# A change to a kernel

A Trainium2 kernel in raw Bass. Each change is traced through the code before it is run; then its result is given, and at the end why.

## The inputs

From the reference program:

~~~python
kernel_name = 'mk_gnn_resnorm_d2_gnn_r64_11d99d'
~~~

The reference program's inputs, by name, type and shape:

~~~text
x: float32 [50000, 256]
src: int32 [25000]
dst: int32 [25000]
edge_weight: float32 [25000]
node_vec: float32 [50000]
L0_gnn_W_mean: float32 [256, 256]
L0_gnn_b_mean: float32 [256]
L0_gnn_W_ego: float32 [256, 128]
L0_gnn_b_ego: float32 [128]
L0_gnn_W_nb: float32 [256, 128]
L0_gnn_b_nb: float32 [128]
L0_gnn_gate_weight: float32 []
L0_gnn_gate_bias: float32 []
L1_gnn_W1: float32 [4, 256, 256]
L1_gnn_b1: float32 [4, 256]
L1_gnn_W2: float32 [4, 256, 64]
L1_gnn_b2: float32 [4, 64]
L1_gnn_A1: float32 [4, 129, 129]
L1_gnn_ab1: float32 [4, 129]
L1_gnn_A2: float32 [4, 129, 1]
L1_gnn_ab2: float32 [4, 1]
~~~

## The kernel

This version passes the check below. Parts that the changes do not touch are left out, as marked.

~~~python
import numpy as np
import concourse.bass as bass
from concourse import mybir
from contextlib import ExitStack
F32, F32R, F16 = mybir.dt.float32, mybir.dt.float32r, mybir.dt.float16
BF16, I32 = mybir.dt.bfloat16, mybir.dt.int32
ALU, ACT = mybir.AluOpType, mybir.ActivationFunctionType
AX = mybir.AxisListType
P, D = 128, 256
HEADS, HID, FEAT = 4, 256, 64
ATT = 2 * FEAT + 1
EPS = 1e-5
HALF = 5
CHUNK = 4
class Steps:
    def __init__(self, eng, sem, base=0):
        self.eng, self.sem, self.base, self.n = eng, sem, base, 0
    def done(self, ins):
        ins.then_inc(self.sem, 1)
        self.n += 1
    def wait(self, back=0):
        self.eng.wait_ge(self.sem, self.base + (self.n - back))
# ... lines 23 to 34 left out
def skewed(eng, n, unroll, stages):
    def step(j, q):
        for fn, lag in stages:
            t = j * unroll + (q - lag)
            if not isinstance(t, int) or 0 <= t < n:
                fn(t, (q - lag) % unroll)
    rounds, left = n // unroll, n % unroll
    for j in range(min(2, rounds)):
        for q in range(unroll):
            step(j, q)
    if rounds > 2:
        with eng.Fori(2, rounds) as j:
            for q in range(unroll):
                step(j, q)
    for q in range(left + max(lag for _, lag in stages)):
        step(rounds, q)
def straight(n, unroll, stages):
    for k in range(n + max(lag for _, lag in stages)):
        for fn, lag in stages:
            if 0 <= k - lag < n:
                fn(k - lag, (k - lag) % unroll)
def after(t, k):
    return not isinstance(t, int) or t >= k
def row1(ap):
    return ap.unsqueeze(0)
def build(nc, x, src, dst, edge_weight, node_vec, W_mean, b_mean, W_ego, b_ego, W_nb, b_nb, gate_weight,
          gate_bias, W1, b1, W2, b2, A1, ab1, A2, ab2, out):
    N, E = x.shape[0], src.shape[0]
    NT = N // P
# ... lines 64 to 66 left out
    ET = EC + 1
# ... lines 68 to 70 left out
    with ExitStack() as ctx:
        def sb(n, s, d=F32):
            return ctx.enter_context(nc.sbuf_tensor(n, s, d))
        def sem(n):
            return ctx.enter_context(nc.semaphore(n))
        part = [ExitStack()]
        def tmp(n, s, d=F32):
            return part[0].enter_context(nc.sbuf_tensor(n, s, d))
# ... lines 79 to 81 left out
        bank = [ctx.enter_context(nc.psum_tensor(f"bank{i}", [P, 512], F32)) for i in range(8)]
        U = D + P
# ... lines 84 to 90 left out
        DIG = 256
        ident = sb("ident", [P, P])
        iota_d = sb("iota_d", [P, DIG], F16)
        iota_p = sb("iota_p", [P, 1])
        below = sb("below", [P, P])
        zero_row = sb("zero_row", [P, U])
        NB = 512
        AB = HEADS * ATT
        bias_all = sb("bias_all", [P, NB])
# ... lines 100 to 105 left out
        eps_c = sb("eps_c", [P, 1])
        b1c = sb("b1c", [P, 2 * HEADS])
# ... lines 108 to 113 left out
        ab2b = sb("ab2b", [P, HEADS])
# ... lines 115 to 120 left out
        head_end = sb("head_end", [P, ET])
        pad_neg = sb("pad_neg", [P, ET])
        head_n = sb("head_n", [P, 4])
# ... lines 124 to 133 stand in the diff
        row_r, row_nb = sb("row_r", [P, NT + 1]), sb("row_nb", [P, NT + 1])
        dig = sb("dig", [P, 2, ET])
        earlier16 = sb("earlier16", [P, P], F16)
        rest16 = sb("rest16", [P, P], F16)
        ones16 = sb("ones16", [P, P], F16)
        one_row = sb("one_row", [P, DIG])
        BASE = 1 << 15
        assert P * ET < BASE
        ident16 = sb("ident16", [P, P], F16)
# ... lines 143 to 153 left out
        CLEARS = 19
# ... lines 155 to 162 left out
        planes_ready, nibbles_counted, spread_ready, counted = (sem(n) for n in (
            "planes_ready nibbles_counted spread_ready counted").split())
        dve1 = sem("dve1")
        dve_at = [0]
        act1 = sem("act1")
        act_hop = sem("act_hop")
        pool_hop, dve_hop = sem("pool_hop"), sem("dve_hop")
        pc = [0]
        with nc.Block() as block:
            @block.sync
            def _(sp):
                n = [0]
                def load(dst_, src_):
                    sp.dma_start(dst_, src_).then_inc(in_sem, 16)
# ... lines 177 to 339 left out
        XB = 3
        X = [tmp(f"X{s}", [P, HALF, D]) for s in range(XB)]
        H = [tmp(f"H{s}", [P, HALF, U]) for s in range(2)]
        XR = 4
# ... lines 344 to 396 left out
        AC = 8
        acc = [tmp(f"acc{q}", [P, D]) for q in range(AC)]
        cn = [tmp(f"cn{q}", [P, U]) for q in range(RS)]
        AR = 4
# ... lines 401 to 416 left out
        NODE, PRODS = (1, 2, 3), (5, 6, 7)
# ... lines 418 to 427 left out
        with nc.Block() as block:
# ... lines 429 to 867 left out
            def _(pe):
                t_ = nc.tensor
                def turn(p):
                    if p:
                        pe.wait_ge(xt_copied, p)
                    for t in range(2 * p, min(2 * p + 2, NT + 1)):
                        h, k = t // HALF, t % HALF
                        if k == 0:
                            pe.wait_ge(x_in[h % XB], (h // XB + 1) * 16)
                        for c in range(2):
                            o = t % 2 * D + c * P
                            ins = t_.transpose(bank[0][:, o:o + P], X[h % XB][:, k, c * P:(c + 1) * P], ident[:, :])
                    ins.then_inc(xt_ready, 1)
# ... lines 881 to 955 left out
                def product_carry():
                    pe.wait_ge(turned_out, PAIRS + 1)
                    for c in range(2):
                        ins = t_.matmul(bank[6][:, 0:384], accT[0][:, 0, c * P:(c + 1) * P], w_nb[:, c, :],
# ... lines 960 to 981 left out
                for b in NODE:
                    ins = t_.matmul(bank[b][:, 0:384], ident[:, :], w_node[:, 0, :], start=True, stop=True)
# ... lines 984 to 989 left out
        US = ET // 2
# ... lines 991 to 993 left out
        u_x = [tmp(f"u_x{s}", [P, 4, D]) for s in range(2)]
        u_st = tmp("u_st", [P, 4, 6])
        u_mv = [tmp(f"u_mv{s}", [P, 4, 2]) for s in range(2)]
# ... lines 997 to 1004 stand in the diff
        w_most, w_least = tmp("w_most", [P, MB]), tmp("w_least", [P, MB])
        w_pow, w_up = tmp("w_pow", [P, MB], I32), tmp("w_up", [P, MB], I32)
        w_down = tmp("w_down", [P, MB])
        w_turned, up_ready, up_rows, rows_read, w1_scaled = (sem(n) for n in (
            "w1_turned w1_up_ready w1_up_rows w1_rows_read w1_scaled").split())
        hidT = [tmp(f"hidT{m}", [P, 512]) for m in range(8)]
# ... lines 1011 to 1016 left out
        h_in = [sem(f"h_in{s}") for s in range(2)]
        last_in, last_done = sem("last_in"), sem("last_done")
        OU, OLEFT = NT // OS, NT % OS
        assert OU == US - 1 and 0 < OLEFT < OS
        att = tmp("att", [P, AB])
        ajunk = tmp("ajunk", [P, AB])
        d_slot = tmp("d_slot", [P, 2, HEADS])
        u_full = sem("u_full")
# ... lines 1025 to 1036 stand in the diff
            @block.gpsimd
            def _(pool):
                g = nc.gpsimd
                def fetch(u, s):
                    if after(u, 2):
# ... lines 1042 to 1066 left out
                skewed(pool, US, 2, [(gate, 1), (fetch, 0)])
            @block.sync
            def _(sp):
                def keep_x(u, s):
# ... lines 1071 to 1076 stand in the diff
                                 feat[s][:, :, :]).then_inc(f_out[s], 16)
                def load_h(u, s):
                    if after(u, 2):
                        sp.wait_ge(o_done, u * OS - OS)
                    if isinstance(u, int) and u == OU:
                        sp.dma_start(h_row[s][:, 0:OLEFT, :], h_main[:, OU * OS:NT, 1, 0:D]).then_inc(h_in[s], 16)
                    else:
                        sp.dma_start(h_row[s][:, :, :], h_main[:, bass.ds(u * OS, OS), 1, 0:D]).then_inc(h_in[s], 16)
                def keep_o(u, s):
                    if isinstance(u, int) and u == OU:
                        sp.wait_ge(o_done, NT)
                        sp.dma_start(o_main[:, OU * OS:NT, :], o_row[s][:, 0:OLEFT, :]).then_inc(o_out[s], 16)
                    else:
# ... lines 1090 to 1096 stand in the diff
                    sp.wait_ge(o_out[s], US // 2 * 16)
                sp.wait_ge(last_done, 1)
                sp.dma_start(out[N - P:N], o_last[:, :]).then_inc(o_out[0], 16)
                sp.wait_ge(o_out[0], US // 2 * 16 + 16)
            @block.scalar
            def _(act):
                a = nc.scalar
                def root(u, s):
                    act.wait_ge(v_mv, u * 4 + 4)
                    a.activation(u_sd[:, :], u_mv[s][:, :, 1], ACT.Sqrt, bias=eps_c[:, 0:1]).then_inc(v_sd, 1)
# ... lines 1107 to 1130 stand in the diff
                    if after(u, 2):
                        act.wait_ge(a_ready, u * 2 - 2)
                        act.wait_ge(f_ready, u * 2 - 2)
                    for h in range(2):
                        a.activation(catT[s][:, k, h, :, :], bank[4 + k][:, h * 2 * P:(h + 1) * 2 * P]
                                     .rearrange("p (b e) -> p b e", b=2), ACT.Identity,
                                     bias=b2c[:, 2 * k + h:2 * k + h + 1]).then_inc(cat_ready, 1)
                def seed(u, b):
# ... lines 1139 to 1147 left out
                def seed_1(u, s):
# ... lines 1149 to 1151 left out
                def relu_2(u, s):
                    relu(u, 2)
                def relu_4(u, s):
                    relu(u, 4)
                def relu_6(u, s):
# ... lines 1157 to 1159 left out
                def features_1(u, s):
                    features(u, s, 1)
                def norm_o(u, s, k):
# ... lines 1163 to 1167 left out
                    if not left or k < OLEFT:
                        t = u * OS + k
                        a.activation(o_row[s][:, k, :], h_row[s][:, k, :], ACT.Identity, bias=row_nb[:, bass.ds(t, 1)],
                                     scale=row_r[:, bass.ds(t, 1)]).then_inc(o_done, 1)
# ... lines 1172 to 1175 left out
                def norm_o_2(u, s):
                    norm_o(u, s, 2)
                def norm_o_3(u, s):
                    norm_o(u, s, 3)
                act.wait_ge(last_in, 16)
# ... lines 1181 to 1189 stand in the diff
                def stat(u, s):
                    dve.wait_ge(u_gated, u + 1)
                    if after(u, 2):
                        dve.wait_ge(v_x, u * 4 - 4)
                    dve.sem_inc(dve_hop, 1)
# ... lines 1195 to 1203 left out
                def scale(u, s):
                    dve.wait_ge(v_sd, u + 1)
                    if after(u, 1):
                        dve.wait_ge(v_x, u * 4)
                    v.reciprocal(u_r[:, :], u_sd[:, :]).then_inc(v_r, 1)
                    dve.wait_ge(v_r, u + 1)
                    v.scalar_tensor_tensor(out=u_nb[:, :], in0=u_mv[s][:, :, 0], scalar=-1.0, in1=u_r[:, :],
# ... lines 1211 to 1224 stand in the diff
                        dve.wait_ge(f_out[s], (u - s) * 8)
                    at = FEAT + 32 * part
                    for e in range(4):
                        ins = v.transpose(feat[s][e * 32:(e + 1) * 32, :, :]
                                          .rearrange("p b (h f) -> p h b f", h=HEADS)[:, :, :, at - FEAT:at - FEAT + 32],
                                          catT[s][at:at + 32, :, :, :, e * 32:(e + 1) * 32]
                                          .rearrange("p k h b e -> p (k h) b e"))
                    ins.then_inc(f_ready, 1)
                def dots(u, s, b):
# ... lines 1234 to 1242 left out
                    for h in range(HEADS):
                        sl = slice(h * ATT, (h + 1) * ATT)
                        v.scalar_tensor_tensor(out=ajunk[:, sl], in0=att[:, sl], scalar=0.0, in1=a2b[:, sl],
                                               op0=ALU.max, op1=ALU.mult, accum_out=d_slot[:, b, h:h + 1])\
# ... lines 1247 to 1255 stand in the diff
                    relu(u, 3)
                def relu_5(u, s):
# ... lines 1258 to 1301 stand in the diff
                    dots(u, s, 1)
                st = Steps(dve, dve1, dve_at[0])
                def scale_w1():
# ... lines 1305 to 1329 left out
                    for i in range(2):
                        sl = slice(i * 512, (i + 1) * 512)
                        for c in range(2):
                            v.tensor_tensor(w1f[:, c, sl], w1f[:, c, sl], bank[i][:, :], ALU.mult)\
                                .then_inc(rows_read, 1)
                    dve.wait_ge(rows_read, 4)
                    st.done(v.tensor_copy(w1h[:, :, :], w1f[:, :, :]))
                    st.wait()
                    st.done(v.tensor_tensor(w1l[:, :, :], w1f[:, :, :], w1h[:, :, :], ALU.subtract))
# ... lines 1339 to 1373 stand in the diff
                def features(u, k):
                    if k == 0:
                        pe.wait_ge(act_hid, u * 4 + 4)
                        pe.wait_ge(dve_hid, u * 4 + 4)
                        if after(u, 1):
                            pe.wait_ge(cat_ready, u * 4)
                    for h in range(2):
                        for c in range(2):
                            m = 2 * (2 * k + h) + c
                            for side in range(2):
                                ins = t_.matmul(bank[4 + k][side * FEAT:(side + 1) * FEAT, h * 2 * P:(h + 1) * 2 * P],
# ... lines 1385 to 1387 left out
                def scores(u, s, b):
                    pe.wait_ge(cat_ready, u * 4 + 4)
                    pe.wait_ge(s_seeded, u * 4 + 2 * b + 2)
                    for k in range(2):
                        for h in range(2):
                            ins = t_.matmul(bank[6 + k][:, h * ATT:(h + 1) * ATT], catT[s][:, k, h, b, :],
# ... lines 1394 to 1406 left out
                def hidden_3_4(u, s):
                    hidden(u, s, 3)
                    hidden(u, s, 4)
                def hidden_5(u, s):
                    hidden(u, s, 5)
                def scores_1(u, s):
                    scores(u, s, 1)
                def hidden_6(u, s):
                    hidden(u, s, 6)
                def hidden_7(u, s):
                    hidden(u, s, 7)
                for k in range(2):
                    ins = t_.matmul(bank[6 + k][:, 0:AB // 2], ident[:, :], ab1b[:, 0:AB // 2], start=True, stop=True)
                ins.then_inc(opened_s, 1)
                for m in range(MB):
                    for c in range(2):
                        o = (2 * m + c) % 4 * P
                        ins = t_.transpose(bank[2 + m // 2][:, o:o + P], w1f[:, c, m * P:(m + 1) * P], ident[:, :])
                ins.then_inc(w_turned, 1)
                pe.wait_ge(up_ready, 1)
                for m in range(MB):
                    o = m % 4 * P
                    ins = t_.transpose(bank[m // 4][:, o:o + P],
# ... lines 1430 to 1493 stand in the diff
                def load(u, s):
                    if u >= RING:
                        sp.wait_ge(z_seeded, u - (RING - 1))
                        sp.wait_ge(val_ready, u - (RING - 1))
                    sp.dma_start(er[s][:, :, :], edge_tab[bass.ds(u * 2, 2)].rearrange("b p d -> p b d"))\
                        .then_inc(er_in[s], 16)
                straight(ET // 2, RING, [(load, 0)])
            @block.gpsimd
# ... lines 1502 to 1507 stand in the diff
                def put(t, q):
                    s = t // 2 % RING
                    pool.wait_ge(zo_ready, t + 1)
                    pool.sem_inc(pool_hop, 1)
                    g.indirect_dma_start(out=out, out_offset=bass.IndirectOffsetOnAxis(idx_s[:, t, 3:4], 0),
                                         in_=zo[s][:, q, :], in_offset=None, bounds_check=last,
# ... lines 1514 to 1516 left out
                g.indirect_dma_start(out=out, out_offset=bass.IndirectOffsetOnAxis(fix_i[:, 1:2], 0),
                                     in_=fix_o[:, :], in_offset=None, bounds_check=last, oob_is_err=False)\
                    .then_inc(fo_out, 16)
                for s in range(RING):
                    pool.wait_ge(zo_out[s], SLOTS[s] * 32 + IN0[s])
                pool.wait_ge(fo_out, 16)
# ... lines 1523 to 1531 stand in the diff
                        act.wait_ge(zo_ready, 2 * (u - RING) + 2)
                    elif u == 0:
                        act.wait_ge(z_opened, 1)
                    a.activation(bank[Z0 + s][:, :].rearrange("p (b d) -> p b d", b=2), er[s][:, :, 0:D], ACT.Copy)\
                        .then_inc(z_seeded, 1)
                def choose(u, s):
                    if after(u, 2):
                        act.wait_ge(head_used, u * 2 - 2)
                    for k in range(2):
# ... lines 1541 to 1549 stand in the diff
                        act.wait_ge(zo_out[s], u // RING * 32 + IN0[s])
                    for k in range(2):
# ... lines 1552 to 1558 stand in the diff
                a.activation(fix_o[:, :], fix_z[:, :], ACT.Identity, bias=fix_s[:, 3:4], scale=fix_s[:, 2:3])\
                    .then_inc(fo_ready, 1)
            @block.vector
            def _(dve):
                v = nc.vector
                st = Steps(dve, dve1, dve_at[0])
# ... lines 1565 to 1611 stand in the diff
                    dve.sem_inc(dve_hop, 1)
                    v.tensor_tensor(val[s][:, :, :].rearrange("p b (h f) -> p b h f", h=HEADS),
                                    er[s][:, :, D:2 * D].rearrange("p b (h f) -> p b h f", h=HEADS),
                                    wgt[:, bass.ds(u * 2, 2), :].unsqueeze(3).to_broadcast([P, 2, HEADS, FEAT]),
                                    ALU.mult).then_inc(val_ready, 1)
                def add(u, s):
                    dve.wait_ge(val_ready, u + 1)
# ... lines 1619 to 1627 left out
                def stat(u, s):
                    dve.wait_ge(z_ready, u + 1)
                    for k in range(2):
                        v.bn_stats(z_st[:, 2 * s + k, :], bank[Z0 + s][:, k * D:(k + 1) * D]).then_inc(zst, 1)
                def aggr(u, s):
                    dve.wait_ge(zst, u * 2 + 2)
# ... lines 1634 to 1639 stand in the diff
                        dve.wait_ge(zo_ready, 2 * (u - RING) + 2)
                    v.reciprocal(z_r[:, 2 * s:2 * s + 2], z_d[:, 2 * s:2 * s + 2]).then_inc(zr, 1)
                def shift(u, s):
                    dve.wait_ge(zr, u + 1)
                    v.scalar_tensor_tensor(out=z_b[:, 2 * s:2 * s + 2], in0=z_mv[:, 2 * s:2 * s + 2, 0], scalar=-1.0,
                                           in1=z_r[:, 2 * s:2 * s + 2], op0=ALU.mult, op1=ALU.mult).then_inc(znb, 1)
                def finish(u, s):
                    if u == ET // 2 - 1:
                        dve.wait_ge(agg_ready, ET)
                        v.tensor_tensor(tail[:, :].rearrange("p (h f) -> p h f", h=HEADS),
# ... lines 1650 to 1658 stand in the diff
                                        bank[0][:, 0:D].rearrange("p (h f) -> p h f", h=HEADS),
                                        fix_w[:, 2, :].unsqueeze(2).to_broadcast([P, HEADS, FEAT]), ALU.mult))
                st.wait()
                st.done(v.tensor_scalar(fix_w[:, 0, :], fix_w[:, 0, :], 1e-10, None, ALU.add))
# ... lines 1663 to 1678 left out
                st.done(v.reciprocal(fix_s[:, 2:3], fix_s[:, 1:2]))
                st.wait()
                v.scalar_tensor_tensor(out=fix_s[:, 3:4], in0=fix_mv[:, 0:1], scalar=-1.0, in1=fix_s[:, 2:3],
                                       op0=ALU.mult, op1=ALU.mult).then_inc(fnb, 1)
            @block.tensor
# ... lines 1684 to 1691 stand in the diff
                    pe.wait_ge(agg_ready, u * 2 + 2)
                    t_.matmul(bank[Z0 + s][:, :], ident[:, :], agg[s][:, :, :].rearrange("p b d -> p (b d)"),
                              start=False, stop=True, skip_group_check=True).then_inc(z_ready, 1)
# ... lines 1695 to 1729 left out
~~~

## The check

Each version is built for the chip and then run in the instruction-level simulator with its race detector on. The run must end, and the outputs must be finite and agree with the reference within bounds. A version can fail by a data race, a semaphore race, a deadlock, NaN or inf, wrong values, a read of memory that it has not written, or a refusal by the build. The simulator fills memory that was never written with NaN and refuses most reads of bytes that still belong to an earlier tile. The race detector takes semaphore waits and drains, with what follows from them, as order. Queue order serves between TensorE's matmuls and transposes, except in the row-tile case below; on another engine it does not order a compute instruction's write after an earlier compute instruction's read, whatever the distance. It also counts as data races, when nothing orders them, two engines on one PSUM bank and 32-partition quadrant, reads included; two matmuls from different row tiles of one tiling mode into one bank and quadrant; and two Pool instructions in which different Q7 cores both read or both write the same 16 partitions, the cores being counted from each operand's start partition. A wait on an engine's compute instruction covers its earlier compute instructions. Most reads of SBUF or PSUM bytes last written under another tensor's name are refused, padding included.

## Change 1, to the kernel above

~~~diff
--- before.py
+++ after.py
@@ -124,10 +124,6 @@
         fix_i = sb("fix_i", [P, 4], I32)
         earlier_same = sb("earlier_same", [P, P])
         score = sb("score", [P, ET, HEADS])
-        mx = sb("mx", [P, 2, HEADS])
-        mx_row = sb("mx_row", [P, 1])
-        mx_less = sb("mx_less", [P, HEADS])
-        table_try = sb("table_try", [P, 1])
         wgt = sb("wgt", [P, ET, HEADS])
         nv = sb("nv", [P, NT + 1])
         gates = sb("gates", [P, NT + 1, 3])
@@ -997,8 +993,11 @@
         u_sd = tmp("u_sd", [P, 4])
         u_r = tmp("u_r", [P, 4])
         u_nb = tmp("u_nb", [P, 4])
-        xh = [tmp(f"xh{s}", [P, 2, 512], F16) for s in range(2)]
-        xl = [tmp(f"xl{s}", [P, 2, 512], F16) for s in range(2)]
+        eh = [tmp(f"eh{s}", [P, 4 * D], F16) for s in range(2)]
+        el = tmp("el", [P, 4 * D], F16)
+        xh = [tmp(f"xh{s}", [P, 8, P], F16) for s in range(2)]
+        xl = [tmp(f"xl{s}", [P, 8, P], F16) for s in range(2)]
+        HB = (2, 3, 0, 1)
         MB = 2 * HEADS
         X_UP = float(1 << 11)
         TOP = 13
@@ -1025,12 +1024,10 @@
         u_in = [sem(f"u_in{s}") for s in range(2)]
         u_scaled, u_gated, u_sum = sem("u_scaled"), sem("u_gated"), sem("u_sum")
         opened_s, s_seeded = sem("scores_opened"), sem("scores_seeded")
-        names = ("v_stat v_mv v_sd v_r v_nb v_x t_ready t_high t_low w1_ready act_hid dve_hid w2_ready "
+        names = ("v_stat v_mv v_sd v_r v_nb v_x t_high t_low h_turned l_turned w1_ready act_hid dve_hid w2_ready "
                  "cat_ready f_ready a_ready at_read dots_done sc_done").split()
-        (v_stat, v_mv, v_sd, v_r, v_nb, v_x, t_ready, t_high, t_low, w1_ready, act_hid, dve_hid, w2_ready,
+        (v_stat, v_mv, v_sd, v_r, v_nb, v_x, t_high, t_low, h_turned, l_turned, w1_ready, act_hid, dve_hid, w2_ready,
          cat_ready, f_ready, a_ready, at_read, dots_done, sc_done) = (sem(n) for n in names)
-        mx_ready, mx_turned, mx_found, mx_spread = (sem(n) for n in (
-            "mx_ready mx_turned mx_found mx_spread").split())
         x_out = [sem(f"x_out{s}") for s in range(2)]
         f_out = [sem(f"f_out{s}") for s in range(2)]
         with nc.Block() as block:
@@ -1071,6 +1068,16 @@
                     sp.wait_ge(v_x, u * 4 + 4)
                     sp.dma_start(edge_tab[bass.ds(u * 2, 2), :, 0:D].rearrange("b p d -> p b d"),
                                  u_x[s][:, 0:2, :]).then_inc(x_out[s], 16)
+                def turn_h(u, s):
+                    sp.wait_ge(t_high, u + 1)
+                    if after(u, 2):
+                        sp.wait_ge(w1_ready, u * 8 - 8)
+                    sp.dma_start_transpose(xh[s][:, :, :], eh[s][:, :]).then_inc(h_turned, 16)
+                def turn_l(u, s):
+                    sp.wait_ge(t_low, u + 1)
+                    if after(u, 2):
+                        sp.wait_ge(w1_ready, u * 8 - 8)
+                    sp.dma_start_transpose(xl[s][:, :, :], el[:, :]).then_inc(l_turned, 16)
                 def keep_f(u, s):
                     sp.wait_ge(f_ready, u * 2 + 2)
                     sp.dma_start(edge_tab[bass.ds(u * 2, 2), :, D:2 * D].rearrange("b p d -> p b d"),
@@ -1090,7 +1097,7 @@
                         sp.wait_ge(o_done, u * OS + OS)
                         sp.dma_start(o_main[:, bass.ds(u * OS, OS), :], o_row[s][:, :, :]).then_inc(o_out[s], 16)
                 sp.dma_start(h_last[:, :], hc_tab[N - P:N, 1, 0:D]).then_inc(last_in, 16)
-                skewed(sp, US, 2, [(keep_f, 4), (keep_o, 4), (keep_x, 0), (load_h, 2)])
+                skewed(sp, US, 2, [(keep_o, 4), (turn_l, 1), (keep_f, 4), (keep_x, 0), (turn_h, 0), (load_h, 2)])
                 for s in range(2):
                     sp.wait_ge(x_out[s], US // 2 * 16)
                     sp.wait_ge(f_out[s], US // 2 * 16)
@@ -1107,24 +1114,24 @@
                 def norm(u, s):
                     act.wait_ge(v_nb, u + 1)
                     if after(u, 2):
-                        act.wait_ge(t_ready, u - 1)
+                        act.wait_ge(t_low, u - 1)
                         act.wait_ge(x_out[s], (u - s) * 8)
                     for k in range(4):
                         a.activation(u_x[s][:, k, :], u_h[s][:, k, :], ACT.Identity, bias=u_nb[:, k:k + 1],
                                      scale=u_r[:, k:k + 1]).then_inc(v_x, 1)
                 def high(u, s):
-                    act.wait_ge(t_ready, u + 1)
+                    act.wait_ge(v_x, u * 4 + 4)
                     if after(u, 2):
-                        act.wait_ge(w1_ready, u * 8 - 8)
-                    for c in range(2):
-                        a.activation(xh[s][:, c, :], bank[c][:, :], ACT.Copy, scale=X_UP).then_inc(t_high, 1)
+                        act.wait_ge(h_turned, u * 16 - 16)
+                    a.activation(eh[s][:, :], u_x[s][:, :, :].rearrange("p k d -> p (k d)"), ACT.Copy, scale=X_UP)\
+                        .then_inc(t_high, 1)
                 def relu(u, m):
                     act.wait_ge(w1_ready, u * 8 + (m + 1))
                     if m == 0 and isinstance(u, int) and u == 0:
                         act.wait_ge(w1_scaled, 1)
                     if m == 0 and after(u, 1):
                         act.wait_ge(w2_ready, u * 2)
-                    a.activation(hidT[m][:, :], bank[2 + m % 2][:, :], ACT.Relu, bias=b1c[:, m:m + 1])\
+                    a.activation(hidT[m][:, :], bank[HB[m % 4]][:, :], ACT.Relu, bias=b1c[:, m:m + 1])\
                         .then_inc(act_hid, 1)
                 def features(u, s, k):
                     act.wait_ge(w2_ready, u * 2 + (k + 1))
@@ -1181,9 +1188,8 @@
                 a.activation(o_last[:, :], h_last[:, :], ACT.Identity, bias=row_nb[:, NT:NT + 1],
                              scale=row_r[:, NT:NT + 1]).then_inc(last_done, 1)
                 skewed(act, US, 2, [(norm_o_0, 3), (norm_o_1, 3), (seed_0, 3), (features_0, 3), (relu_0, 2),
-                                    (features_1, 3), (root, 0), (relu_2, 2), (norm, 0), (relu_4, 2), (norm_o_2, 3),
-                                    (seed_1, 3), (high, 1), (norm_o_3, 3), (relu_6, 2)])
-                a.activation(table_try[:, :], zero_row[:, 0:1], ACT.Exp)
+                                    (features_1, 3), (root, 0), (relu_2, 2), (norm, 0), (relu_4, 2), (high, 0),
+                                    (norm_o_2, 3), (seed_1, 3), (norm_o_3, 3), (relu_6, 2)])
             @block.vector
             def _(dve):
                 v = nc.vector
@@ -1211,14 +1217,15 @@
                                            op0=ALU.mult, op1=ALU.mult).then_inc(v_nb, 1)
                 def relu(u, m):
                     dve.wait_ge(w1_ready, u * 8 + (m + 1))
-                    v.tensor_scalar(hidT[m][:, :], bank[2 + m % 2][:, :], b1c[:, m:m + 1], 0.0, ALU.add, ALU.max)\
+                    v.tensor_scalar(hidT[m][:, :], bank[HB[m % 4]][:, :], b1c[:, m:m + 1], 0.0, ALU.add, ALU.max)\
                         .then_inc(dve_hid, 1)
                 def low(u, s):
-                    for c in range(2):
-                        dve.wait_ge(t_high, u * 2 + (c + 1))
-                        v.scalar_tensor_tensor(out=xl[s][:, c, :], in0=bank[c][:, :], scalar=X_UP,
-                                               in1=xh[s][:, c, :], op0=ALU.mult, op1=ALU.subtract)\
-                            .then_inc(t_low, 1)
+                    dve.wait_ge(t_high, u + 1)
+                    if after(u, 1):
+                        dve.wait_ge(l_turned, u * 16)
+                    v.scalar_tensor_tensor(out=el[:, :], in0=u_x[s][:, :, :].rearrange("p k d -> p (k d)"),
+                                           scalar=X_UP, in1=eh[s][:, :], op0=ALU.mult, op1=ALU.subtract)\
+                        .then_inc(t_low, 1)
                 def turn_feat(u, s, part):
                     dve.wait_ge(cat_ready, u * 4 + 4)
                     if after(u, 2) and part == 0:
@@ -1247,9 +1254,7 @@
                             .then_inc(dots_done, 1)
                     if b:
                         dve.wait_ge(dots_done, u * 8 + 8)
-                        v.tensor_tensor(score[:, bass.ds(u * 2, 2), :], d_slot[:, :, :],
-                                        ab2b[:, :].unsqueeze(1).to_broadcast([P, 2, HEADS]), ALU.add)\
-                            .then_inc(sc_done, 1)
+                        v.tensor_copy(score[:, bass.ds(u * 2, 2), :], d_slot[:, :, :]).then_inc(sc_done, 1)
                 def relu_1(u, s):
                     relu(u, 1)
                 def relu_3(u, s):
@@ -1258,44 +1263,10 @@
                     relu(u, 5)
                 def relu_7(u, s):
                     relu(u, 7)
-                def last(u):
-                    return isinstance(u, int) and u == US - 1
                 def feat_0(u, s):
                     turn_feat(u, s, 0)
                 def feat_1(u, s):
-                    if not last(u):
-                        turn_feat(u, s, 1)
-                def last_feat(u, s):
-                    if last(u):
-                        turn_feat(u, s, 1)
-                MANY = ET - 8
-                def leak(lo, hi):
-                    dve.wait_ge(sc_done, hi // 2)
-                    st.done(v.scalar_tensor_tensor(out=score[:, lo:hi, :], in0=score[:, lo:hi, :], scalar=0.2,
-                                                   in1=score[:, lo:hi, :], op0=ALU.mult, op1=ALU.max))
-                def mask(lo, hi):
-                    st.wait()
-                    st.done(v.tensor_tensor(score[:, lo:hi, :], score[:, lo:hi, :], pad_neg[:, lo:hi].unsqueeze(2)
-                                            .to_broadcast([P, hi - lo, HEADS]), ALU.add))
-                def most(lo, hi, k):
-                    st.wait()
-                    st.done(v.tensor_reduce(mx[:, k, :], score[:, lo:hi, :].rearrange("p t h -> p h t"), AX.X,
-                                            ALU.max))
-                def most_so_far(u, s):
-                    if isinstance(u, int) and u >= US - 3:
-                        {US - 3: lambda: leak(0, MANY), US - 2: lambda: mask(0, MANY),
-                         US - 1: lambda: most(0, MANY, 0)}[u]()
-                def most_of_all():
-                    leak(MANY, ET)
-                    mask(MANY, ET)
-                    most(MANY, ET, 1)
-                    st.wait()
-                    v.tensor_tensor(mx[:, 0, :], mx[:, 0, :], mx[:, 1, :], ALU.max).then_inc(mx_ready, 1)
-                    dve.wait_ge(mx_turned, 1)
-                    v.tensor_reduce(mx_row[0:HEADS, :], bank[0][0:HEADS, 0:P], AX.X, ALU.max).then_inc(mx_found, 1)
-                    dve.wait_ge(mx_spread, 1)
-                    st.done(v.tensor_scalar(mx_less[:, :], bank[1][:, 0:HEADS], -1.0, None, ALU.mult))
-                    st.wait()
+                    turn_feat(u, s, 1)
                 def dots_0(u, s):
                     dots(u, s, 0)
                 def dots_1(u, s):
@@ -1339,35 +1310,26 @@
                     st.wait()
                     dve.sem_inc(w1_scaled, 1)
                 scale_w1()
-                skewed(dve, US, 2, [(stat, 0), (feat_1, 4), (relu_1, 2), (scale, 0), (most_so_far, 3), (feat_0, 3),
-                                    (relu_3, 2), (dots_0, 3), (last_feat, 3), (relu_5, 2), (low, 1), (dots_1, 3), (relu_7, 2)])
-                most_of_all()
+                skewed(dve, US, 2, [(stat, 0), (low, 1), (feat_1, 4), (relu_1, 2), (scale, 0), (feat_0, 3), (relu_3, 2),
+                                    (dots_0, 3), (relu_5, 2), (dots_1, 3), (relu_7, 2)])
                 dve_at[0] = st.base + st.n
             @block.tensor
             def _(pe):
                 t_ = nc.tensor
-                def turn(u, s):
-                    pe.wait_ge(v_x, u * 4 + 4)
-                    if after(u, 1):
-                        pe.wait_ge(t_low, u * 2)
-                    else:
-                        pe.wait_ge(rows_read, 4)
-                    for c in range(2):
-                        for k in range(4):
-                            ins = t_.transpose(bank[c][:, k * P:(k + 1) * P], u_x[s][:, k, c * P:(c + 1) * P],
-                                               ident[:, :])
-                    ins.then_inc(t_ready, 1)
                 def hidden(u, s, m):
                     if m == 0:
-                        pe.wait_ge(t_low, u * 2 + 2)
+                        pe.wait_ge(h_turned, u * 16 + 16)
                         if isinstance(u, int) and u == 0:
                             pe.wait_ge(w1_scaled, 1)
-                    if m > 1 or after(u, 1):
-                        pe.wait_ge(act_hid if m % 2 == 0 else dve_hid, u * 4 + m // 2)
+                    if m > 3 or after(u, 1):
+                        pe.wait_ge(act_hid if m % 2 == 0 else dve_hid, u * 4 + (m // 2 - 1))
                     n = 0
                     for w, xx in ((w1h, xh), (w1l, xh), (w1h, xl)):
+                        if m == 0 and xx is xl:
+                            pe.wait_ge(l_turned, u * 16 + 16)
                         for c in range(2):
-                            ins = t_.matmul(bank[2 + m % 2][:, :], w[:, c, m * P:(m + 1) * P], xx[s][:, c, :],
+                            ins = t_.matmul(bank[HB[m % 4]][:, :], w[:, c, m * P:(m + 1) * P],
+                                            xx[s][:, :, :].rearrange("p (k c) e -> p c k e", c=2)[:, c, :, :],
                                             start=n == 0, stop=n == 5)
                             n += 1
                     ins.then_inc(w1_ready, 1)
@@ -1430,64 +1392,44 @@
                                        w_up[:, m:m + 1].bitcast(F32).to_broadcast([P, P]), ident[:, :])
                 ins.then_inc(up_rows, 1)
                 skewed(pe, US, 2, [(hidden_0, 1), (features_0_1, 2), (hidden_1, 1), (hidden_2, 1), (scores_0, 2),
-                                   (hidden_3_4, 1), (turn, 0), (hidden_5, 1), (scores_1, 2), (hidden_6, 1),
-                                   (hidden_7, 1)])
-                pe.wait_ge(mx_ready, 1)
-                t_.transpose(bank[0][0:HEADS, 0:P], mx[:, 0, :], ident[:, :]).then_inc(mx_turned, 1)
-                pe.wait_ge(mx_found, 1)
-                t_.transpose(bank[1][:, 0:HEADS], mx_row[0:HEADS, 0:1].to_broadcast([HEADS, P]),
-                             ident[0:HEADS, 0:HEADS]).then_inc(mx_spread, 1)
+                                   (hidden_3_4, 1), (hidden_5, 1), (scores_1, 2), (hidden_6, 1), (hidden_7, 1)])
         give_back()
         RING = 6
         SLOTS = [len(range(s, ET // 2, RING)) for s in range(RING)]
         LASTS = (ET // 2 - 1) % RING
         Z0 = 2
+        raw = tmp("raw", [P, ET, HEADS])
         w_sum = tmp("w_sum", [P, ET, HEADS])
         back = tmp("back", [P, ET, HEADS])
         goes_back = tmp("goes_back", [P, ET])
         stops_back = tmp("stops_back", [P, ET])
         tail = tmp("tail", [P, D])
         w_end = tmp("w_end", [P, HEADS, ET])
-        WEIGHTS = (0, 12, 24, 40, 64, 96, 140, ET)
+        mx = tmp("mx", [P, HEADS])
+        mxa = tmp("mxa", [P, HEADS])
         er = [tmp(f"er{s}", [P, 2, 2 * D]) for s in range(RING)]
         val = [tmp(f"val{s}", [P, 2, D]) for s in range(RING)]
         agg = [tmp(f"agg{s}", [P, 2, D]) for s in range(RING)]
         zo = [tmp(f"zo{s}", [P, 2, D]) for s in range(RING)]
         pick = [tmp(f"pick{b}", [P, P]) for b in range(4)]
         z_st, z_mv = tmp("z_st", [P, 2 * RING, 6]), tmp("z_mv", [P, 2 * RING, 2])
-        z_d, z_r, z_b = (tmp(n, [P, 2 * RING]) for n in ("z_d", "z_r", "z_b"))
+        z_v, z_d, z_r, z_b = (tmp(n, [P, 2 * RING]) for n in ("z_v", "z_d", "z_r", "z_b"))
         fix_e, fix_z, fix_o = tmp("fix_e", [P, 2 * D]), tmp("fix_z", [P, D]), tmp("fix_o", [P, D])
         fix_st, fix_mv, fix_s = tmp("fix_st", [P, 6]), tmp("fix_mv", [P, 2]), tmp("fix_s", [P, 4])
         fix_w = tmp("fix_w", [P, 3, HEADS])
         fix_row = tmp("fix_row", [P, 1])
         fix_at = tmp("fix_at", [P, 1], I32)
-        (w_ready, den_ready, val_ready, agg_ready, pick_ready, head_used,
-         tail_ready, z_ready, zst, zmv, zsd, zr, znb, zo_ready, fix_x_in, at_ready, sums_ready,
+        (mx_ready, mxa_ready, sub_done, w_ready, den_ready, val_ready, agg_ready, pick_ready, head_used,
+         tail_ready, z_ready, zst, zmv, zvar, zsd, zr, znb, zo_ready, fix_x_in, at_ready, sums_ready,
          fvar, fsd, fnb, fo_ready, fo_out) = (sem(n) for n in (
-             "w_ready w_den_ready val_ready agg_ready pick_ready head_used "
-             "tail_ready z_ready z_stat z_aggr z_sd z_r z_nb zo_ready fix_x_in fix_at_ready sums_ready "
+             "mx_ready mxa_ready sub_done w_ready w_den_ready val_ready agg_ready pick_ready head_used "
+             "tail_ready z_ready z_stat z_aggr z_var z_sd z_r z_nb zo_ready fix_x_in fix_at_ready sums_ready "
              "fix_var fix_sd fix_nb fix_o_ready fix_o_out").split())
         er_in = [sem(f"er_in{s}") for s in range(RING)]
         z_opened, z_seeded = sem("z_opened"), sem("z_seeded")
         zo_out = cn_out[0:RING]
         IN0 = [(len(range(2 * q, ET, RS)) + len(range(2 * q + 1, ET, RS))) * 16 for q in range(RING)]
         pair_rows = edge_tab.rearrange("b p d -> (b p) d")
-        def ahead(t):
-            return -1 if t < RING else 0
-        def stat_lag(t):
-            return 1 if t < 8 else 2
-        def scale_lag(t):
-            return 2 if t < 8 else 3
-        def norm_lag(t):
-            return 2 if t < 8 else 3 if t < 40 else 4
-        def at_once(t):
-            return 0
-        def staged(n, ring, stages):
-            for k in range(-1, n + 5):
-                for fn, lag in stages:
-                    for t in range(max(0, k - 5), min(n, k + 2)):
-                        if t + lag(t) == k:
-                            fn(t, t % ring)
         with nc.Block() as block:
             @block.sync
             def _(sp):
@@ -1502,6 +1444,8 @@
             def _(pool):
                 g = nc.gpsimd
                 last = pool.to_reg(N - 1)
+                pool.wait_ge(mx_ready, 1)
+                g.partition_all_reduce(mxa[:, :], mx[:, :], P, bass.bass_isa.ReduceOp.max).then_inc(mxa_ready, 1)
                 pool.wait_ge(at_ready, 1)
                 g.indirect_dma_start(out=fix_e[:, :], out_offset=None, in_=pair_rows,
                                      in_offset=bass.IndirectOffsetOnAxis(fix_at[:, :], 0)).then_inc(fix_x_in, 16)
@@ -1523,9 +1467,8 @@
             @block.scalar
             def _(act):
                 a = nc.scalar
-                for h in range(HEADS):
-                    a.activation(wgt[:, :, h], score[:, :, h], ACT.Exp, bias=mx_less[:, h:h + 1]).then_inc(w_ready, 1)
-                a.activation(table_try[:, :], zero_row[:, 0:1], ACT.Sqrt)
+                act.wait_ge(sub_done, 1)
+                a.activation(wgt[:, :, :], raw[:, :, :], ACT.Exp).then_inc(w_ready, 1)
                 def seed(u, s):
                     act.wait_ge(er_in[s], u // RING * 16 + 16)
                     if u >= RING:
@@ -1541,9 +1484,8 @@
                         a.activation(pick[u % 2 * 2 + k][:, :], ident[:, :], ACT.Copy,
                                      scale=head_end[:, bass.ds(u * 2 + k, 1)]).then_inc(pick_ready, 1)
                 def root(u, s):
-                    act.wait_ge(zmv, 2 * u + 2)
-                    a.activation(z_d[:, 2 * s:2 * s + 2], z_mv[:, 2 * s:2 * s + 2, 1], ACT.Sqrt, bias=eps_c[:, 0:1])\
-                        .then_inc(zsd, 1)
+                    act.wait_ge(zvar, u + 1)
+                    a.activation(z_d[:, 2 * s:2 * s + 2], z_v[:, 2 * s:2 * s + 2], ACT.Sqrt).then_inc(zsd, 1)
                 def norm(u, s):
                     act.wait_ge(znb, u + 1)
                     if u >= RING:
@@ -1552,7 +1494,7 @@
                         q = 2 * s + k
                         a.activation(zo[s][:, k, :], bank[Z0 + s][:, k * D:(k + 1) * D], ACT.Identity,
                                      bias=z_b[:, q:q + 1], scale=z_r[:, q:q + 1]).then_inc(zo_ready, 1)
-                staged(ET // 2, RING, [(root, stat_lag), (seed, ahead), (choose, ahead), (norm, norm_lag)])
+                straight(ET // 2, RING, [(root, 3), (seed, 0), (choose, 0), (norm, 5)])
                 act.wait_ge(fvar, 1)
                 a.activation(fix_s[:, 1:2], fix_s[:, 0:1], ACT.Sqrt).then_inc(fsd, 1)
                 act.wait_ge(fnb, 1)
@@ -1565,47 +1507,48 @@
                 st.done(v.memset(goes_back[:, 0:1], 0.0))
                 st.done(v.tensor_copy(goes_back[:, 1:ET], same[:, ET - 1:0:-1]))
                 st.done(v.tensor_scalar(fix_row[:, :], head_n[:, 0:1], 1.0, 1.0, ALU.max, ALU.subtract))
+                for h in range(HEADS):
+                    st.done(v.tensor_scalar(score[:, :, h], score[:, :, h], ab2b[:, h:h + 1], None, ALU.add))
                 st.wait()
                 st.done(v.scalar_tensor_tensor(out=fix_at[:, :], in0=fix_row[:, :], scalar=float(P),
                                                in1=iota_p[:, :], op0=ALU.mult, op1=ALU.add))
+                st.done(v.scalar_tensor_tensor(out=raw[:, :, :], in0=score[:, :, :], scalar=0.2,
+                                               in1=score[:, :, :], op0=ALU.mult, op1=ALU.max))
                 st.done(v.tensor_scalar(stops_back[:, :], goes_back[:, :], -1.0, 1.0, ALU.mult, ALU.add))
                 st.wait()
                 dve.sem_inc(at_ready, 1)
+                st.done(v.tensor_tensor(raw[:, :, :], raw[:, :, :],
+                                        pad_neg[:, :].unsqueeze(2).to_broadcast([P, ET, HEADS]), ALU.add))
+                st.wait()
+                v.tensor_reduce(mx[:, :], raw[:, :, :].rearrange("p t h -> p h t"), AX.X, ALU.max)\
+                    .then_inc(mx_ready, 1)
+                dve.wait_ge(mxa_ready, 1)
                 for h in range(HEADS):
-                    dve.wait_ge(w_ready, h + 1)
+                    ins = v.tensor_scalar(raw[:, :, h], raw[:, :, h], mxa[:, h:h + 1], 0.0, ALU.subtract, ALU.min)
+                ins.then_inc(sub_done, 1)
+                dve.wait_ge(w_ready, 1)
+                for h in range(HEADS):
                     st.done(v.tensor_tensor_scan(w_sum[:, :, h], same[:, :], wgt[:, :, h], 0.0, ALU.mult, ALU.add))
                 st.wait()
                 st.done(v.tensor_tensor(back[:, :, :], w_sum[:, ::-1, :],
                                         stops_back[:, :].unsqueeze(2).to_broadcast([P, ET, HEADS]), ALU.mult))
-                st.done(v.memset(agg[RING - 1][:, 1, :], 0.0))
+                st.done(v.tensor_tensor(w_end[:, :, :], w_sum[:, :, :].rearrange("p t h -> p h t"),
+                                        head_end[:, :].unsqueeze(1).to_broadcast([P, HEADS, ET]), ALU.mult))
                 st.wait()
                 for h in range(HEADS):
                     st.done(v.tensor_tensor_scan(back[:, :, h], goes_back[:, :], back[:, :, h], 0.0, ALU.mult, ALU.add))
-                st.wait()
-                def divide(u, s):
-                    for lo, hi in zip(WEIGHTS, WEIGHTS[1:]):
-                        if 2 * u == max(lo - 2, 0):
-                            run = back[:, ET - hi:ET - lo, :]
-                            st.done(v.tensor_scalar(run, run, 1e-10, None, ALU.add))
-                            st.wait()
-                            st.done(v.reciprocal(run, run))
-                            st.wait()
-                            v.tensor_tensor(wgt[:, lo:hi, :], wgt[:, lo:hi, :], run[:, ::-1, :], ALU.mult)\
-                                .then_inc(den_ready, 1)
-                def head_totals(u, s):
-                    if u == 50:
-                        st.done(v.tensor_tensor(w_end[:, :, :], w_sum[:, :, :].rearrange("p t h -> p h t"),
-                                                head_end[:, :].unsqueeze(1).to_broadcast([P, HEADS, ET]), ALU.mult))
-                    if u == 56:
-                        st.wait()
-                        st.done(v.tensor_reduce(fix_w[:, 0, :], w_end[:, :, :], AX.X, ALU.add))
-                    if u == 62:
-                        st.wait()
-                        st.done(v.tensor_scalar(fix_w[:, 1, :], w_sum[:, ET - 1, :], 1e-10, None, ALU.add))
-                        st.done(v.tensor_scalar(fix_w[:, 2, :], fix_w[:, 0, :], 1e-10, None, ALU.add))
-                        st.wait()
+                st.done(v.tensor_reduce(fix_w[:, 0, :], w_end[:, :, :], AX.X, ALU.add))
+                st.done(v.memset(agg[RING - 1][:, 1, :], 0.0))
+                st.wait()
+                st.done(v.tensor_scalar(back[:, :, :], back[:, :, :], 1e-10, None, ALU.add))
+                st.done(v.tensor_scalar(fix_w[:, 1, :], w_sum[:, ET - 1, :], 1e-10, None, ALU.add))
+                st.done(v.tensor_scalar(fix_w[:, 2, :], fix_w[:, 0, :], 1e-10, None, ALU.add))
+                st.wait()
+                st.done(v.reciprocal(back[:, :, :], back[:, :, :]))
+                st.wait()
+                v.tensor_tensor(wgt[:, :, :], wgt[:, :, :], back[:, ::-1, :], ALU.mult).then_inc(den_ready, 1)
+                dve.wait_ge(den_ready, 1)
                 def weigh(u, s):
-                    dve.wait_ge(den_ready, len([lo for lo in WEIGHTS[:-1] if lo <= 2 * u]))
                     dve.wait_ge(er_in[s], u // RING * 16 + 16)
                     if u >= RING:
                         dve.wait_ge(agg_ready, 2 * (u - RING) + 2)
@@ -1634,6 +1577,10 @@
                     dve.sem_inc(dve_hop, 1)
                     for k in range(2):
                         v.bn_aggr(z_mv[:, 2 * s + k, :], z_st[:, 2 * s + k, :]).then_inc(zmv, 1)
+                def variance(u, s):
+                    dve.wait_ge(zmv, u * 2 + 2)
+                    v.tensor_scalar(z_v[:, 2 * s:2 * s + 2], z_mv[:, 2 * s:2 * s + 2, 1], EPS, None, ALU.add)\
+                        .then_inc(zvar, 1)
                 def scale(u, s):
                     dve.wait_ge(zsd, u + 1)
                     if u >= RING:
@@ -1650,9 +1597,8 @@
                                         agg[LASTS][:, 1, :].rearrange("p (h f) -> p h f", h=HEADS),
                                         fix_w[:, 1, :].unsqueeze(2).to_broadcast([P, HEADS, FEAT]), ALU.mult)\
                             .then_inc(tail_ready, 1)
-                staged(ET // 2, RING, [(divide, at_once), (stat, stat_lag), (weigh, at_once), (aggr, stat_lag),
-                                       (scale, scale_lag), (add, at_once), (finish, at_once), (shift, scale_lag),
-                                       (head_totals, at_once)])
+                straight(ET // 2, RING, [(stat, 3), (weigh, 0), (aggr, 3), (scale, 4), (add, 0), (finish, 0), (variance, 3),
+                                         (shift, 4)])
                 dve.wait_ge(sums_ready, 1)
                 st.done(v.tensor_tensor(fix_w[:, 0, :], bank[1][:, D:D + HEADS], fix_w[:, 0, :], ALU.add))
                 st.done(v.tensor_tensor(fix_z[:, :].rearrange("p (h f) -> p h f", h=HEADS),
@@ -1684,8 +1630,7 @@
             def _(pe):
                 t_ = nc.tensor
                 for s in range(RING):
-                    ins = t_.matmul(bank[Z0 + s][:, :], ident16[:, :],
-                                    iota_d[:, :].unsqueeze(1).to_broadcast([P, 2, DIG]), start=True, stop=True)
+                    ins = t_.matmul(bank[Z0 + s][:, :], ident[:, :], bias_all[:, :], start=True, stop=True)
                 ins.then_inc(z_opened, 1)
                 def join(u, s):
                     pe.wait_ge(z_seeded, u + 1)
~~~

### Trace

1. Hunks in order.
   - mx, mx_row, mx_less and table_try leave the long-lived SBUF set.
   - eh[2], el, and reshaped xh and xl (8 by P, F16) arrive, with HB=(2,3,0,1).
   - t_ready becomes h_turned and l_turned; the mx semaphores go.
   - SP gains turn_h at lag 0 and turn_l at lag 1.
   - ACT: norm waits t_low, high writes eh, relu reads bank HB[m%4].
   - DVE: low writes el, dots copies d_slot, and the early maximum goes.
   - PE: turn goes, and hidden has new waits and banks.
   - Last part: raw, mx, mxa, z_v, a Pool all-reduce, one Exp, one den_ready, `straight` schedules, and the opening matmul with bias_all.

2. Layout of the transposes. eh column k*256+c*128+p goes to block j=2k+c of xh, partition p. PE reads `"p (k c) e -> p c k e"`, so c selects the feature half and k the edge tile. The moving operand is 4*128=512 columns, one bank. The type is F16, the destination is SBUF, and the issuer is SP, all allowed by the Trainium skill's DMA page on transposes. Both kinds of transpose come from SP, so this is one stream. The shape closes.

3. Hidden banks. m=4 reuses bank 2 and waits act_hid >= 4u+1, which is relu_0. m=5 waits dve_hid >= 4u+1, m=6 waits 4u+2. For u=1, m=0 waits act_hid >= 3, which is relu_4 of tile 0, the last reader of bank 2. m=2 waits 4, relu_6, bank 0. For u=0, w1_scaled follows the reads of the scale rows in banks 0 and 1. No missing wait here.

4. Buffer reuse.
   - u_x[s]: norm(2) waits t_low >= 1; low(0) had waited t_high >= 1, so high(0) also finished reading. x_out covers the store.
   - eh[s]: high(2) waits h_turned >= 16, meant as turn_h(0); low(0) is covered by t_low.
   - el: low(1) waits l_turned >= 16, turn_l(0).
   - xh and xl: turn_h(2) and turn_l(2) wait w1_ready >= 8, all hidden(0).
   The intended slots are right provided each DMA count identifies its DMA.

5. Does l_turned identify its DMA? turn_l(1) waits t_low >= 2. low(1) waits l_turned >= 16 before it writes el. So turn_l(0) has its full 16 before turn_l(1) can issue, and in the middle, u=20, low(20) waits 320 first. One transfer at a time; this closes.

6. Does h_turned identify its DMA? The increment is `sp.dma_start_transpose(xh[s][:, :, :], eh[s][:, :]).then_inc(h_turned, 16)`. turn_h(0) issues at t_high >= 1. turn_h(1) needs only t_high >= 2 and has no w1_ready wait. high(1) waits v_x >= 8, and its h_turned wait is guarded by after(u, 2). norm(1) needs v_nb >= 2, from scale(1), which needs v_sd >= 2 and v_x >= 4.

7. Could another path hold turn_h(1) until turn_h(0) has landed? ACT in trip 1 runs root(1), norm(1), high(1); relu is at lag 2 and is absent. DVE in trip 1 runs stat(1), low(0), scale(1). low(0) waits t_high >= 1 only. SP in trip 1 runs turn_l(0), keep_x(1), turn_h(1); turn_l(0) waits t_low >= 1, and an issue on SP does not await the earlier DMA. Nothing consumes h_turned before turn_h(1). Both transposes can be in flight.

8. Middle trip, u=20. turn_h(20) waits w1_ready >= 152, hidden through tile 18. high(20) waits h_turned >= 304, turns through 18. relu_4(18) on ACT and relu_1(18) on DVE imply turn 18 again. turn_h(19) is required by hidden(19,0), whose w1_ready counts 153 and up are waited for by nobody before turn_h(20). So neither `w1_ready` nor `h_turned` orders turn 20 after turn 19, and the same holds at the last u.

9. What does the PE wait mean then? `pe.wait_ge(h_turned, u * 16 + 16)` for u=0 is 16. The increments of turn_h(0) and turn_h(1) both go to h_turned. The Trainium skill's DMA page on why a DMA increments by 16 says that two in-flight DMAs sharing one semaphore let early engine completions of the second fill the count of the first, and asks for one semaphore per in-flight slot. It also says completion is not FIFO per issuing engine. With two xh slots and one h_turned, the wait at 16 can be met by increments of either. The other two-slot DMA streams use indexed semaphores: u_in[s], x_out[s], f_out[s], h_in[s]. This is a semaphore race.

10. Deadlock in the loop? DVE trip k begins with low(k-1), needing high(k-1) and turn_l(k-2). SP issues turn_l(k-2) in trip k-1, behind turn_h(k-2), which needs only hidden(k-4). PE hidden_0(k-2) needs turn_l(k-2), then relus of trip k free its banks. keep_f(k-4) comes after turn_l(k-1) and needs feat_1(k-4), after low(k-1). No cycle appears.

11. Softmax part. raw is written after st.wait on the biased score; mx_ready, mxa_ready, sub_done and w_ready chain DVE, Pool, DVE and ACT. All operands are SBUF, legal for Pool. mxa is written by the all-reduce before its read. Subtracting the maximum over all partitions makes exponents at most 0, and 1e-10 guards the reciprocal. den_ready is waited for once.

12. Last loop. root(k-3) waits zvar k-2, produced at lag 3. seed(k) waits zo_ready 2(k-6)+2, and norm(k-6) ran in trip k-1. z_v slot reuse at distance 6 follows scale, which waited zsd. bias_all opens the banks, and ACT overwrites the values in seed. It closes from the printed lines. The SBUF total cannot be formed; eh and el add 6 KiB.

13. Weighing. Layout, bank rotation, slots and the softmax chain hold. The fault is the shared h_turned, present at turns 0 and 1 independent of values. Stale xh data would be its consequence, but the forecast is that the unordered increments against PE's wait at 16 are reported first, as a semaphore race. Some doubt remains over how strictly the detector treats DMAs of one queue.

Verdict before the run: it fails with a semaphore race (chance of passing: 24 in 100).

### Result

The version failed with a semaphore race.

~~~text
SemaphoreRace: SP (I-19002) increments semaphore 205:h_turned from 16 to 32 and is not ordered after PE (I-20149)'s wait for it >= 16, which can be met by SP (I-18996) (incremented it to 16) and also by this update: on hardware the wait may pass after either.
~~~

## Trying a fix

Steps 6 to 9 found this fault. SP I-18996 and I-19002 are successive `turn_h` transposes, raising semaphore 205, `h_turned`, to 16 and from 16 to 32; PE I-20149 is `hidden` waiting for 16. A repair must order each issue after its predecessor's landing; SP can wait there without another semaphore.

~~~diff
--- before.py
+++ after.py
@@ -1071,4 +1071,6 @@
                 def turn_h(u, s):
                     sp.wait_ge(t_high, u + 1)
+                    if after(u, 1):
+                        sp.wait_ge(h_turned, u * 16)
                     if after(u, 2):
                         sp.wait_ge(w1_ready, u * 8 - 8)
~~~

Before `turn_h(u)` issues, the u earlier transposes have given all u * 16 increments, so its own come after everything that PE's or ACT's lower waits count. The new wait looks only at a DMA that SP issued earlier, so it closes no cycle, and it needs no new semaphore or SBUF. `l_turned` is already serialized through `low`. The remaining risk is a second fault, in left-out lines or in the rewritten softmax part, that the race hid. Chance of passing: 80 in 100.

The patched version passed the check.

The pass confirms that `sp.wait_ge(h_turned, u * 16)` cures the race; it was not run on a chip. It orders more than needed: high transposes of different slots no longer overlap. "A repair must order each issue after its predecessor's landing" is too strong: with one semaphore per slot, only the same slot's previous transpose has to land first. `turn_l` needs no such line, since `low` waits for `l_turned`.

## Why change 1 failed

For a wait for at least a count, an increment that the wait did not count is safe when it is ordered after the wait, or after the increments that the wait counted. The message states the first half, and the patch supplies the second.

Before the change no DMA stood in this hand-off: `xh` and `xl` were written by ACT and DVE instructions, and PE waited for DVE's `t_low`, whose increments come in order from one engine.

A chip could be harmed too. The Trainium skill's DMA page reports stale reads seen on trn2 when two DMAs in flight fill each other's count. PE could then read part of `xh[0]` before it lands.

The trace in hindsight. The forecast was right. Steps 6, 7 and 9 decided it and hold, but for one detail: step 9 says that the other two-slot DMA streams use indexed semaphores, while `turn_l` fills the two `xl` slots under the one `l_turned`, which step 5 shows to be safe. Step 8's figures recount correctly: 152 is 19 tiles of 8, and 304 is 19 turns of 16.

Two details in step 10 are false. DVE trip k begins with `stat(k)`, and `low(k-1)` comes second. The other is "`turn_h(k-2)`, which needs only `hidden(k-4)`": it also needs `high(k-2)`, through `sp.wait_ge(t_high, u + 1)`. No cycle follows from either.

Step 12 lets `bias_all` open the banks, but the lines that fill it are left out. The first result settles the detector doubt of step 13: being issued from one queue does not order the increments of two transposes. The patched version leaves the transpose layout, the bank waits of `hidden`, the softmax part and the last loop as they were, and its pass speaks against none of steps 2, 3, 11 and 12.

To carry over. When a change moves a double-buffered hand-off to DMAs that share one counting semaphore, check that each later DMA is issued either after every wait that its increments could meet but that does not count them, or after the increments that those waits count have all arrived. An added buffer slot gives neither order.
